# A change to a kernel

A Trainium2 kernel in raw Bass. Each change is traced through the code before it is run; then its result is given, and at the end why.

## The inputs

From the reference program:

~~~python
kernel_name = 'mk_metaformer_d2_conv_nchw128_0a6681'
~~~

The reference program's inputs, by name, type and shape:

~~~text
x: float32 [2, 128, 64, 64]
L0_conv_b1_offw: float32 [2, 128, 1, 1]
L0_conv_b1_offb: float32 [2]
L0_conv_b1_modw: float32 [1, 128, 1, 1]
L0_conv_b1_modb: float32 [1]
L0_conv_b1_regw: float32 [256, 128, 1, 1]
L0_conv_b1_gng: float32 [256]
L0_conv_b1_gnb: float32 [256]
L0_conv_b2_offw: float32 [2, 128, 1, 1]
L0_conv_b2_offb: float32 [2]
L0_conv_b2_modw: float32 [1, 128, 1, 1]
L0_conv_b2_modb: float32 [1]
L0_conv_b2_regw: float32 [256, 128, 1, 1]
L0_conv_b2_gng: float32 [256]
L0_conv_b2_gnb: float32 [256]
L0_conv_b3_offw: float32 [18, 128, 3, 3]
L0_conv_b3_offb: float32 [18]
L0_conv_b3_modw: float32 [9, 128, 3, 3]
L0_conv_b3_modb: float32 [9]
L0_conv_b3_regw: float32 [256, 128, 3, 3]
L0_conv_b3_gng: float32 [256]
L0_conv_b3_gnb: float32 [256]
L0_conv_b4_offw: float32 [98, 128, 7, 7]
L0_conv_b4_offb: float32 [98]
L0_conv_b4_modw: float32 [49, 128, 7, 7]
L0_conv_b4_modb: float32 [49]
L0_conv_b4_regw: float32 [256, 128, 7, 7]
L0_conv_b4_gng: float32 [256]
L0_conv_b4_gnb: float32 [256]
L0_conv_pool_w: float32 [256, 128, 1, 1]
L0_conv_pool_gng: float32 [256]
L0_conv_pool_gnb: float32 [256]
L0_conv_fuse_w: float32 [128, 1280, 1, 1]
L0_conv_fuse_gng: float32 [128]
L0_conv_fuse_gnb: float32 [128]
L0_ffn_router_w: float32 [128, 8]
L0_ffn_router_b: float32 [8]
L0_ffn_expert_w: float32 [8, 128, 128]
L0_ffn_expert_b: float32 [8, 128]
L1_conv_in_proj_w: float32 [512, 128]
L1_conv_dwconv_w: float32 [512, 1, 5, 5]
L1_conv_conv1d_w: float32 [256, 1, 4]
L1_conv_conv1d_b: float32 [256]
L1_conv_x_proj_w: float32 [40, 256]
L1_conv_dt_proj_w: float32 [256, 8]
L1_conv_dt_proj_b: float32 [256]
L1_conv_A_log: float32 [256, 16]
L1_conv_D: float32 [256]
L1_conv_out_proj_w: float32 [128, 256]
L1_conv_ca_fc1_w: float32 [16, 256]
L1_conv_ca_fc2_w: float32 [256, 16]
L1_conv_sa_conv_w: float32 [1, 2, 7]
L1_ffn_gate_w: float32 [64, 128]
L1_ffn_gate_b: float32 [64]
L1_ffn_weight1: float32 [64, 129, 512]
L1_ffn_weight2: float32 [64, 513, 128]
~~~

## The kernel

This version passes the check below. Parts that the changes do not touch are left out, as marked.

~~~python
from contextlib import ExitStack
import numpy as np
import concourse.bass as bass
from concourse import mybir
ALU = mybir.AluOpType
ACT = mybir.ActivationFunctionType
F32 = mybir.dt.float32
I32 = mybir.dt.int32
AX_X = mybir.AxisListType.X
P = 128
B = 2
H = W = 64
L = H * W
N = B * L
TILE = 128
TILES = N // TILE
TPG = 4
GROUPS = TILES // TPG
GPB = GROUPS // B
SPAN = TPG * TILE
O = 256
HALVES = O // P
BRANCHES = [("b4", 7), ("b3", 3), ("b1", 1), ("b2", 1)]
# ... lines 24 to 34 left out
    def __init__(self, eng, sem, base=0):
        self.eng, self.sem, self.base, self.n = eng, sem, base, 0
# ... lines 37 to 39 left out
    def settle(self):
        self.eng.wait_ge(self.sem, self.base + self.n)
# ... lines 42 to 46 left out
def tools(nc, ctx, tag):
    held = []
    ctx.callback(lambda: RETIRED.extend(held))
    def sb(name, shape, dt=F32):
        return ctx.enter_context(nc.sbuf_tensor(f"{tag}_{name}", shape, dt))
    def pb(name, shape, dt=F32):
        return ctx.enter_context(nc.psum_tensor(f"{tag}_{name}", shape, dt))
    def sem(name):
        held.append(nc.alloc_semaphore(f"{tag}_{name}"))
        return held[-1]
    return sb, pb, sem
def make_identity(nc, ident):
    with ExitStack() as ctx:
        _, _, sem = tools(nc, ctx, "id")
        filled = sem("filled")
        block = ctx.enter_context(nc.Block())
        @block.gpsimd
        def _(pool):
            nc.gpsimd.memset(ident[:], 0.0).then_inc(filled, 1)
            pool.wait_ge(filled, 1)
            nc.gpsimd.affine_select(out=ident[:], in_=ident[:], compare_op=ALU.not_equal, fill=1.0, base=0,
                                    pattern=[[-1, P]], channel_multiplier=1).then_inc(filled, 1)
            pool.wait_ge(filled, 2)
def layer_norm(nc, tag, ident, x_dram, tok_sb, eps, chan_at=None):
    with ExitStack() as ctx:
        sb, pb, sem = tools(nc, ctx, tag)
# ... lines 73 to 82 left out
        loaded = [sem(f"loaded{s}") for s in range(2)]
        turned = sem("turned")
# ... lines 85 to 92 left out
        steps = sem("steps")
        PER = 3 * TPG + 1
        block = ctx.enter_context(nc.Block())
        @block.sync
        def _(sp):
            for s in range(2):
                sp.dma_start(x_in[s][:], x_dram[0, :, s * SPAN:(s + 1) * SPAN]).then_inc(loaded[s], 16)
            for b in range(B):
                with sp.Fori(0, GPB // 2 - (1 if b == 0 else 0)) as i:
                    for s in range(2):
                        gl = 2 * i + s + (2 if b == 0 else 0)
                        g = b * GPB + gl
                        sp.wait_ge(turned, g - 1)
                        sp.dma_start(x_in[s][:], x_dram[b, :, bass.ds(gl * SPAN, SPAN)]).then_inc(loaded[s], 16)
# ... lines 107 to 164 left out
        def _(pool):
            if tok_sb is None:
                return
            pool.sem_inc(kept, 2)
            with pool.Fori(0, GROUPS // 2) as i:
                for s in range(2):
                    g = 2 * i + s
                    pool.wait_ge(normed, g + 1)
                    nc.gpsimd.tensor_copy(tok_sb[:, bass.ds(g * TPG, TPG), :], nrm[s][:]).then_inc(kept, 1)
            pool.wait_ge(kept, 2 + GROUPS)
# ... lines 175 to 234 left out
        sb, pb, sem = tools(nc, ctx, "ln0")
# ... lines 236 to 246 left out
        cleared = sem("cleared")
        x_loaded = [sem(f"x_loaded{s}") for s in range(2)]
        turned = sem("turned")
# ... lines 250 to 257 left out
        steps = sem("steps")
        PER = 3 * TPG + 1
        block = ctx.enter_context(nc.Block())
# ... lines 261 to 330 left out
        def _(pool):
            nc.gpsimd.memset(zeros[:], 0.0).then_inc(cleared, 1)
            nc.gpsimd.memset(t.xpad, 0.0).then_inc(cleared, 1)
            pool.sem_inc(kept, 2)
            with pool.Fori(0, GROUPS // 2) as i:
                for s in range(2):
                    g = 2 * i + s
                    pool.wait_ge(normed, g + 1)
                    nc.gpsimd.tensor_copy(t.tok[:, bass.ds(g * TPG, TPG), :], nrm[s][:]).then_inc(kept, 1)
            pool.wait_ge(kept, 2 + GROUPS)
# ... lines 341 to 392 left out
        sb, pb, sem = tools(nc, ctx, "df")
# ... lines 394 to 421 left out
        cleared = sem("cleared")
        loaded = t.loaded
# ... lines 424 to 435 left out
        steps = sem("steps")
# ... lines 437 to 445 left out
        summed = sem("summed")
        turned = sem("turned")
# ... lines 448 to 453 left out
        block = ctx.enter_context(nc.Block())
        c3, c1 = 3 * TAPS_OF[0], 3 * (TAPS_OF[0] + TAPS_OF[1])
        conv_taps = sorted(((ky, kx) for kx in range(KMAX) for ky in range(KMAX)), key=lambda t: t == (HALO, HALO))
        def group_loop(eng, unit, after=lambda g, ring, tap: None):
# ... lines 458 to 486 left out
            def settle(b, gl, br):
                sp.wait_ge(stored[br], (b * GPB + gl + 1) * (16 * HALVES))
                sp.sem_inc(y_free, 1)
# ... lines 490 to 528 left out
        def _(pool):
            def unit(g, ring, use, tap, slot, pair):
                n = g * TAPS + tap
                pool.wait_ge(summed, n + 1)
                pool.wait_ge(listed, n + 1)
                pool.sem_inc(fetch, 1)
                for j in range(TPG):
                    nc.gpsimd.indirect_dma_start(
                        corners[slot][:, j].rearrange("p v c -> p (v c)"), None, table,
                        bass.IndirectOffsetOnAxis(ap=rows[slot][:, j:j + 1], axis=0)).then_inc(gathered[slot], 16)
            pool.wait_ge(t.written, 16 * (BORDER_PUTS + B * IMAGE_PUTS))
            group_loop(pool, unit)
# ... lines 541 to 861 left out
        sb, pb, sem = tools(nc, ctx, tag)
# ... lines 863 to 870 left out
        steps = sem("steps")
# ... lines 872 to 874 left out
        block = ctx.enter_context(nc.Block())
        @block.tensor
        def _(pe):
            nc.tensor.matmul(ps[0][:, 0:cols], average[:], mean[:], start=True, stop=True).then_inc(averaged, 1)
            nc.tensor.matmul(ps[1][:, 0:cols], average[:], var[:], start=True, stop=True).then_inc(averaged, 1)
            pe.wait_ge(squared, 1)
            nc.tensor.matmul(ps[2][:, 0:cols], average[:], apart[:], start=True, stop=True).then_inc(averaged, 1)
        @block.scalar
        def _(act):
            act.wait_ge(spread, 1)
            nc.scalar.activation(std[:], gvar[:], ACT.Sqrt, bias=eps_sb[:]).then_inc(rooted, 1)
# ... lines 886 to 913 left out
        sb, pb, sem = tools(nc, ctx, "mx")
# ... lines 915 to 952 left out
        loaded = sem("loaded")
        cleared = sem("cleared")
        placed = sem("placed")
        x_loaded = [sem(f"x_loaded{r}") for r in range(RING)]
        active = sem("active")
# ... lines 958 to 982 left out
        steps = sem("steps")
        block = ctx.enter_context(nc.Block())
        def cols(g):
            return slice(g * SPAN, (g + 1) * SPAN)
# ... lines 987 to 1018 left out
        def _(pool):
            for g in range(GROUPS):
                pool.wait_ge(x_loaded[g % RING], 16 * (g // RING + 1))
                pool.wait_ge(active, g + 1)
                nc.gpsimd.tensor_tensor(x[g % RING][:], x[g % RING][:], fused[:, cols(g)], ALU.add).then_inc(x_ready, 1)
# ... lines 1024 to 1302 left out
def fuse(nc, d, ident, y_dram, stats_sb, mean_sb, x_dram, out_dram, norm_sb):
    with ExitStack() as ctx:
        sb, pb, sem = tools(nc, ctx, "fu")
# ... lines 1306 to 1332 left out
            loaded = sem2("loaded")
            steps = sem2("steps")
# ... lines 1335 to 1337 left out
            def _(sp):
                for dst, src in ((average, "average16"), (average_f, "average8"), (pool_w, "pool_w"),
                                 (fuse_w, "fuse_w"), (gamma, "gn_gamma"), (beta, "gn_beta"),
                                 (gamma_f, "fuse_gamma"), (beta_f, "fuse_beta")):
                    sp.dma_start(dst[:], d[src]).then_inc(loaded, 16)
                sp.wait_ge(loaded, 16 * 8)
            @block.tensor
            def _(pe):
                pe.wait_ge(loaded, 16 * 8)
                for h in range(HALVES):
                    nc.tensor.matmul(ps[:, h * B:(h + 1) * B], pool_w[:, h * P:(h + 1) * P], mean_sb[:],
                                     start=True, stop=True).then_inc(product, 1)
# ... lines 1350 to 1369 left out
        with ExitStack() as c2:
# ... lines 1371 to 1375 left out
            part = sem2("part")
            part_kept = sem2("part_kept")
            loaded = [sem2(f"loaded{s}") for s in range(2)]
            active = sem2("active")
# ... lines 1380 to 1384 left out
            def _(sp):
                sp.sem_inc(multiplied, 2)
                for b in range(B):
                    with sp.Fori(0, GPB // 2) as i:
                        for s in range(2):
                            gl = 2 * i + s
                            g = b * GPB + gl
                            sp.wait_ge(multiplied, g + 1)
                            for t in range(TERMS):
                                br, h = t // HALVES, t % HALVES
                                sp.dma_start(y_in[s][t][:], y_dram[br][b, h, :, bass.ds(gl * SPAN, SPAN)])\
                                    .then_inc(loaded[s], 16)
            @block.scalar
            def _(act):
# ... lines 1399 to 1407 left out
                for b in range(B):
                    with act.Fori(0, GPB // 2) as i:
                        for s in range(2):
# ... lines 1411 to 1413 left out
                            for t in range(TERMS):
                                c = column(b, t // HALVES, t % HALVES)
                                nc.scalar.activation(y_in[s][t][:], y_in[s][t][:], ACT.Relu,
                                                     bias=shift[:, c:c + 1], scale=scale[:, c:c + 1])\
                                    .then_inc(active, 1)
                            act.wait_ge(multiplied, g + 3)
                            nc.scalar.activation(fused[:, bass.ds(g * SPAN, SPAN)], fuse_ps[s][:], ACT.Identity,
                                                 bias=pooled_part[:, b:b + 1]).then_inc(fused_done, 1)
# ... lines 1422 to 1438 left out
            def _(dve):
                with dve.Fori(0, GROUPS) as g:
                    dve.wait_ge(fused_done, g + 3)
                    nc.vector.bn_stats(stats_f[:, bass.ds(g, 1), :].rearrange("p g k -> p (g k)"),
                                       fused[:, bass.ds(g * SPAN, SPAN)]).then_inc(counted, 1)
                dve.wait_ge(counted, GROUPS)
                for b in range(B):
                    nc.vector.bn_aggr(mv[:], stats_f[:, b * GPB:(b + 1) * GPB, :].rearrange("p g k -> p (g k)"))\
                        .then_inc(counted, 1)
                    dve.wait_ge(counted, GROUPS + 3 * b + 1)
                    nc.vector.tensor_copy(mean_f[:, b:b + 1], mv[:, 0:1]).then_inc(counted, 1)
                    nc.vector.tensor_copy(var_f[:, b:b + 1], mv[:, 1:2]).then_inc(counted, 1)
                    dve.wait_ge(counted, GROUPS + 3 * b + 3)
# ... lines 1452 to 1455 left out
        sb, _, sem = tools(nc, ctx, "st")
# ... lines 1457 to 1459 left out
        self.bias = sb("bias", [1, COLS])
# ... lines 1461 to 1463 left out
        self.loaded = sem("loaded")
# ... lines 1465 to 1475 left out
ZX = 2 * DI // P
# ... lines 1477 to 1479 left out
STATES = 16
DT_RANK = 8
CONV1 = 4
SPATIAL = 7
PE_TAPS = 8
POOL_TAPS = 7
def project_and_filter(nc, d, ident, norm_sb, u_dram, total_sb, peak_sb, ztotal_sb, zpeak_sb):
# ... lines 1487 to 1498 left out
    with ExitStack() as ctx:
        sb, pb, sem = tools(nc, ctx, "dw")
# ... lines 1501 to 1511 left out
        loaded = sem("loaded")
        cleared = sem("cleared")
# ... lines 1514 to 1522 left out
        turned = sem("turned")
        totalled = sem("totalled")
        peaked = sem("peaked")
        steps = sem("steps")
        block = ctx.enter_context(nc.Block())
# ... lines 1528 to 1538 left out
        def _(sp):
            sp.dma_start(in_w[:], d["in_w"]).then_inc(loaded, 16)
            sp.dma_start(dw_w[:], d["dw_w"]).then_inc(loaded, 16)
            for m in range(CHUNKS):
                blk, b, c = item(m)
                sp.wait_ge(filtered, m + 1)
                sp.dma_start(u_dram[blk, b, :, c * SPAN:(c + 1) * SPAN], u[m % 4][:]).then_inc(stored[m % 4], 16)
            for s in range(4):
                sp.wait_ge(stored[s], 16 * (CHUNKS // 4))
# ... lines 1548 to 1565 left out
        def _(pe):
# ... lines 1567 to 1575 left out
            def convolve(m):
# ... lines 1577 to 1581 left out
                for k, tap in enumerate(pe_taps):
                    ins = nc.tensor.matmul(conv_ps[m % 4][:], diag[blk % 2][:, k, :], rows_at(m, *tap),
                                           start=(k == 0), stop=(k == PE_TAPS - 1))
                ins.then_inc(conv_done, 1)
            def turn(m):
# ... lines 1587 to 1593 left out
                for j in range(TPG):
                    ins = nc.tensor.transpose(turn_ps[m % 2][:, j, :], u[m % 4][:, j * TILE:(j + 1) * TILE], ident[:])
# ... lines 1596 to 1607 left out
        def _(act):
# ... lines 1609 to 1632 left out
            def add_up(m):
# ... lines 1634 to 1642 left out
                for j in range(TPG):
                    at = b * (TILES // B) + c * TPG + j
                    ins = nc.scalar.activation(junk[m % 2][:, j * P:(j + 1) * P], turn_ps[m % 2][:, j, :], ACT.Copy,
# ... lines 1646 to 1661 left out
        def _(dve):
# ... lines 1663 to 1671 left out
            for first in range(0, CHUNKS, 2):
                both = (first, first + 1)
# ... lines 1674 to 1708 left out
def attention(nc, d, ident, total_sb, peak_sb, ztotal_sb, zpeak_sb, conv1_sb, zs_dram, gate_dram):
    RED = DI // 16
    with ExitStack() as ctx:
        sb, pb, sem = tools(nc, ctx, "at")
# ... lines 1713 to 1718 left out
        both = sb("both", [RED, B])
# ... lines 1720 to 1728 left out
        loaded = sem("loaded")
        steps = sem("steps")
# ... lines 1731 to 1740 left out
        summed = sem("summed")
        gate_done = sem("gate_done")
        block = ctx.enter_context(nc.Block())
        half = SPATIAL // 2
        @block.sync
        def _(sp):
            for dst, src in ((fc1, d["fc1"]), (fc2, d["fc2"]), (conv1_w, d["conv1_w"]),
                             (spatial_w, d["spatial_w"].partition_broadcast(TILES))):
                sp.dma_start(dst[:], src).then_inc(loaded, 16)
# ... lines 1750 to 1752 left out
            sp.dma_start(sides[:, half + L:], zeros[:]).then_inc(written, 16)
# ... lines 1754 to 1760 left out
            for k in range(2):
                for b in range(B):
                    t0 = b * (TILES // B)
                    at = zs_dram[k, b]
                    src = bass.AP(tensor=at.tensor, offset=at.offset, ap=[[P, TILES // B], [1, P + SPATIAL - 1]])
                    sp.dma_start(window[t0:t0 + TILES // B, k, :], src).then_inc(windowed, 16)
# ... lines 1767 to 1770 left out
        def _(pe):
# ... lines 1772 to 1781 left out
            for h in range(HALVES):
                m = nc.tensor.matmul(ps[1][:, h * B:(h + 1) * B], fc2[:, h * P:(h + 1) * P], both[:],
# ... lines 1784 to 1786 left out
        def _(act):
            act.wait_ge(zturned, 2)
            for k in range(2):
                nc.scalar.activation(rows[:, k, :], ps[2 + k][0:TILES, 0:P], ACT.Copy).then_inc(rows_done, 1)
            act.wait_ge(product, 1)
            nc.scalar.activation(hidden[:].rearrange("p k b -> p (k b)"), ps[0][0:RED, 0:2 * B],
                                 ACT.Silu).then_inc(hidden_done, 1)
            act.wait_ge(product, 2)
            nc.scalar.activation(channel[:].rearrange("p h b -> p (h b)"), ps[1][:, 0:HALVES * B],
                                 ACT.Sigmoid).then_inc(channel_done, 1)
            act.wait_ge(summed, 2 * SPATIAL)
            nc.scalar.activation(gate[:], acc[:], ACT.Sigmoid).then_inc(gate_done, 1)
        @block.vector
        def _(dve):
            v = nc.vector
            own = Tally(dve, steps)
            v.memset(zeros[:], 0.0).then_inc(zready, 1)
            own.done(v.tensor_tensor(zmean[:], ztotal_sb[:, 0, :], ztotal_sb[:, 1, :], ALU.add))
# ... lines 1805 to 1807 left out
            for h in range(HALVES):
                own.done(v.tensor_reduce(pooled[:, h, 0, :], total_sb[:, h], AX_X, ALU.add))
                own.done(v.tensor_reduce(pooled[:, h, 1, :], peak_sb[:, h], AX_X, ALU.max))
            own.settle()
            v.tensor_scalar(pooled[:, :, 0, :], pooled[:, :, 0, :], 1.0 / L, None, ALU.mult).then_inc(pool_done, 1)
            dve.wait_ge(hidden_done, 1)
            v.tensor_tensor(both[:], hidden[:, 0, :], hidden[:, 1, :], ALU.add).then_inc(both_done, 1)
            dve.wait_ge(channel_done, 1)
            dve.wait_ge(loaded, 16 * 4)
            for h in range(HALVES):
                for b in range(B):
                    own.done(v.tensor_scalar(conv1_sb[:, h, b, :], conv1_w[:, h, :], channel[:, h, b:b + 1], None,
                                             ALU.mult))
            dve.wait_ge(windowed, 16 * 2 * B)
            for n in range(2 * SPATIAL):
                k, tap = n // SPATIAL, n % SPATIAL
                src = window[:, k, tap:tap + P]
                if n == 0:
                    v.tensor_scalar(acc[:], src, spatial_w[:, 0:1], None, ALU.mult).then_inc(summed, 1)
                else:
                    dve.wait_ge(summed, n)
# ... lines 1829 to 1887 stand in the diff
        one = sb("one", [P, 1])
        low = [sb(f"low{s}", [BC + DT_RANK, SPAN]) for s in range(2)]
# ... lines 1890 to 1902 stand in the diff
        kept = sem("kept")
        stored = [sem(f"stored{s}") for s in range(2)]
        spread = sem("spread")
        valued = sem("valued")
        exped = sem("exped")
        logged = sem("logged")
        bounded = sem("bounded")
        stepped = sem("stepped")
        driven = sem("driven")
        turned = sem("turned")
        turn_kept = sem("turn_kept")
        steps = sem("steps")
        block = ctx.enter_context(nc.Block())
        def cols(c):
# ... lines 1917 to 1925 stand in the diff
            for s in range(2):
# ... lines 1927 to 1936 stand in the diff
                m.then_inc(lowered, 1)
            def widen(c):
                pe.wait_ge(kept, c + 1)
                if c >= 1:
                    pe.wait_ge(valued, 4 * c)
# ... lines 1942 to 1944 left out
            def turn(c):
# ... lines 1946 to 1948 left out
                pe.wait_ge(driven, HALVES * (c + 1))
                for q in range(2):
                    if c >= 1:
                        pe.wait_ge(turn_kept, 2 * (c - 1) + q + 1)
                    for j in range(2):
                        at = (2 * q + j) * TILE
                        for h in range(HALVES):
                            t = nc.tensor.transpose(dut_ps[q][:, j, h * P:(h + 1) * P], du[c % 2][:, h, at:at + TILE],
                                                    ident[:])
                    t.then_inc(turned, 1)
# ... lines 1959 to 1961 left out
            for c in range(GPB):
                if c + 1 < GPB:
                    widen(c + 1)
                if c + 2 < GPB:
                    project(c + 2)
# ... lines 1967 to 1974 stand in the diff
                    act.wait_ge(spread, HALVES * (c - 1))
                    act.wait_ge(turned, 2 * (c - 1))
                    act.wait_ge(stored[c % 2], 16 * (c // 2))
                nc.scalar.activation(low[c % 2][:], low_ps[0:BC + DT_RANK, :], ACT.Copy).then_inc(kept, 1)
            def soften(c):
                s = c % 2
                if c >= 2:
                    act.wait_ge(stepped, HALVES * (c - 1))
                for h in range(HALVES):
                    act.wait_ge(spread, HALVES * c + h + 1)
                    nc.scalar.activation(v_sb[s][h][:], delta_ps[h][:], ACT.Identity,
                                         bias=bias[:, h:h + 1]).then_inc(valued, 1)
                    nc.scalar.activation(e_sb[s][h][:], delta_ps[h][:], ACT.Abs,
                                         bias=bias[:, h:h + 1]).then_inc(valued, 1)
# ... lines 1989 to 1991 left out
                for h in range(HALVES):
                    act.wait_ge(exped, HALVES * c + h + 1)
                    nc.scalar.activation(ln_sb[s][h][:], e_sb[s][h][:], ACT.Ln, bias=one[:]).then_inc(logged, 1)
            def keep_turned(c):
                for q in range(2):
# ... lines 1997 to 2006 stand in the diff
                keep_turned(c)
                if c + 2 < GPB:
                    soften(c + 2)
            nc.scalar.activation(bt_sb[:], bt_ps[:], ACT.Copy).then_inc(turn_kept, 1)
            act.wait_ge(turn_kept, 2 * GPB + 1)
        @block.vector
        def _(dve):
            v = nc.vector
# ... lines 2015 to 2024 stand in the diff
                        dve.wait_ge(steps, own.n - 1)
                        own.done(v.scalar_tensor_tensor(out=poly[h][:], in0=poly[h][:], scalar=term,
                                                        in1=e_sb[s][h][:], op0=ALU.add, op1=ALU.mult))
                for h in both:
                    v.tensor_scalar(large[h][:], e_sb[s][h][:], LIMIT, None, ALU.is_ge).then_inc(bounded, 1)
                for h in both:
                    dve.wait_ge(logged, HALVES * c + h + 1)
                    dve.wait_ge(bounded, HALVES * c + h + 1)
                    dve.wait_ge(steps, own.n - 1)
                    own.done(v.copy_predicated(poly[h][:], large[h][:], ln_sb[s][h][:]))
                for h in both:
# ... lines 2036 to 2049 stand in the diff
    CHUNKS = L // CHUNK
    LANES = STATES * HALVES
    RING = 4
    with ExitStack() as ctx:
        sb, pb, sem = tools(nc, ctx, tag)
        a_log = sb("a_log", [P, HALVES, STATES])
# ... lines 2056 to 2065 left out
        loaded = sem("loaded")
# ... lines 2067 to 2069 left out
        turned = sem("turned")
# ... lines 2071 to 2077 left out
        block = ctx.enter_context(nc.Block())
# ... lines 2079 to 2087 left out
        def _(sp):
            sp.dma_start(a_log[:], d["a_log"]).then_inc(loaded, 16)
            def fetch(ch, n, s):
                k = ch * STATES + n
                sp.wait_ge(read_done, k * HALVES + 2)
                row = c_dram[b, bass.ds(n, 1), ch * CHUNK:(ch + 1) * CHUNK]
                sp.dma_start(c_row[s][:], row.broadcast_to([P, CHUNK])).then_inc(c_loaded[s], 16)
            for ch in range(CHUNKS):
                states(sp, ch, fetch)
        @block.scalar
        def _(act):
# ... lines 2099 to 2101 left out
            def prepare(ch, n, s):
                k = ch * STATES + n
                act.wait_ge(turned, k * HALVES + 2)
                for j in range(TPC):
                    t = ch * TPC + j
                    nc.scalar.activation(product[s][:, j, :], dut_sb[:, t, :], ACT.Copy,
                                         scale=bt_sb[:, t, bass.ds(n, 1)]).then_inc(multiplied, 1)
# ... lines 2109 to 2116 left out
        def _(pool):
            pool.sem_inc(read_done, RING)
            def weigh(ch, n, s):
                k = ch * STATES + n
                pool.wait_ge(c_loaded[s], k * 8 + (16 - 8 * s))
                for h in range(HALVES):
                    u = k * HALVES + h
                    pool.wait_ge(scanned, u + 1 + RING)
                    pool.wait_ge(added, u + 1)
                    nc.gpsimd.tensor_tensor(read[2 * s + h][:], state[2 * s + h][:], c_row[s][:],
                                            ALU.mult).then_inc(read_done, 1)
            for ch in range(CHUNKS):
                states(pool, ch, weigh)
        @block.vector
        def _(dve):
# ... lines 2132 to 2140 left out
            def keep_y(ch, h):
                dve.wait_ge(added, ((ch + 1) * STATES - 1) * HALVES + h + 1 + RING)
                v.tensor_copy(dut_sb[:, ch * TPC:(ch + 1) * TPC, h * P:(h + 1) * P], y_ps[h][:]).then_inc(y_kept, 1)
            def advance(ch, n, s):
                k = ch * STATES + n
                for h in range(HALVES):
                    u = k * HALVES + h
                    dve.wait_ge(decayed, u + 1)
                    dve.wait_ge(turned, u + 1 + RING)
                    dve.wait_ge(read_done, u + 1)
                    dve.wait_ge(carried, u + 1)
                    v.tensor_tensor_scan(out=state[2 * s + h][:], data0=decay[2 * s + h][:], data1=drive_ps[h][:],
                                         initial=carry[:, bass.ds(n, 1), h], op0=ALU.mult,
                                         op1=ALU.add).then_inc(scanned, 1)
# ... lines 2155 to 2210 left out
def gate_and_project(nc, tag, d, b, ident, xs_sb, yt_sb, u_dram, gate_dram, x_dram, out_dram):
    with ExitStack() as ctx:
        sb, pb, sem = tools(nc, ctx, tag)
# ... lines 2214 to 2222 left out
        loaded = [sem(f"loaded{s}") for s in range(2)]
        x_loaded = [sem(f"x_loaded{s}") for s in range(3)]
        weighed = sem("weighed")
        active = sem("active")
        turned = sem("turned")
# ... lines 2228 to 2230 left out
        summed = sem("summed")
        stored = [sem(f"stored{s}") for s in range(3)]
        block = ctx.enter_context(nc.Block())
        def cols(c):
            return slice(c * SPAN, (c + 1) * SPAN)
        @block.sync
        def _(sp):
# ... lines 2238 to 2247 left out
            def store(c):
                sp.wait_ge(summed, c + 1)
                sp.dma_start(out_dram[b, :, cols(c)], x[c % 3][:]).then_inc(stored[c % 3], 16)
# ... lines 2251 to 2261 left out
        def _(dve):
# ... lines 2263 to 2268 left out
            def mix(c):
                s = c % 2
                dve.wait_ge(turned, c + 1)
                if c >= 2:
                    dve.wait_ge(product, c - 1)
                for h in range(HALVES):
                    v.scalar_tensor_tensor(out=gated[s][:, h, :], in0=xs_sb[:, h, cols(c)], scalar=skip[:, h:h + 1],
                                           in1=y_ps[s][:, h, :], op0=ALU.mult, op1=ALU.add).then_inc(skipped, 1)
                dve.wait_ge(active, c + 1)
                dve.wait_ge(skipped, HALVES * (c + 1))
                v.tensor_tensor(gated[s][:], z[s][:], gated[s][:], ALU.mult).then_inc(mixed, 1)
            def finish(c):
                dve.wait_ge(product, c + 1)
                dve.wait_ge(x_loaded[c % 3], 16 * (c // 3 + 1))
                v.tensor_tensor(x[c % 3][:], x[c % 3][:], out_ps[c % 2][:], ALU.add).then_inc(summed, 1)
# ... lines 2284 to 2293 left out
        def _(act):
            for c in range(GPB):
                s = c % 2
                act.wait_ge(weighed, c + 1)
                nc.scalar.activation(z[s][:], z[s][:], ACT.Silu).then_inc(active, 1)
        @block.tensor
        def _(pe):
            pe.wait_ge(w_loaded, 32)
            def turn(c):
# ... lines 2303 to 2308 left out
                t.then_inc(turned, 1)
            def project(c):
                s = c % 2
                pe.wait_ge(mixed, c + 1)
                if c >= 2:
                    pe.wait_ge(summed, c - 1)
# ... lines 2315 to 2324 left out
def convolutions(nc, d, ident, x2, x3):
    def scratch(name, shape):
        return nc.dram_tensor(name, shape, F32, kind="Internal").ap()
    y_dram = [scratch(f"y_{n}", [B, HALVES, P, L]) for n, _ in BRANCHES]
    u_dram = scratch("u", [ZX, B, P, L])
    zs_dram = scratch("zs", [2, B, L + SPATIAL - 1])
    gate_dram = scratch("gate", [B, L])
    c_dram = scratch("c", [B, STATES, L])
    with ExitStack() as ctx:
        sb, _, _ = tools(nc, ctx, "l1")
        conv1_sb = sb("conv1", [P, HALVES, B, CONV1])
# ... lines 2336 to 2338 left out
        with ExitStack() as c1:
            sb1, _, _ = tools(nc, c1, "l1a")
# ... lines 2341 to 2346 left out
            sweep(nc)
            project_and_filter(nc, d, ident, norm_sb, u_dram, total_sb, peak_sb, ztotal_sb, zpeak_sb)
            attention(nc, d, ident, total_sb, peak_sb, ztotal_sb, zpeak_sb, conv1_sb, zs_dram, gate_dram)
        for b in range(B):
            sweep(nc)
# ... lines 2352 to 2364 stand in the diff
SPECIALISTS = 64
HIDDEN = 512
HCH = HIDDEN // P
EPG = 4
EGROUPS = SPECIALISTS // EPG
# ... lines 2370 to 2373 left out
def choose(nc, d, ident, norm_sb, tok_sb, chosen, pooled_sb, w1, w2, w_loaded):
    with ExitStack() as ctx:
        sb, pb, sem = tools(nc, ctx, "ch")
        gate_w = sb("gate_w", [P, B, P])
        gate_b = sb("gate_b", [P, 1])
        prob = sb("prob", [P, L])
        taken = sb("taken", [P, L])
# ... lines 2381 to 2387 left out
        cleared = sem("cleared")
        loaded = sem("loaded")
# ... lines 2390 to 2393 left out
        steps = sem("steps")
        picked = sem("picked")
        turned = sem("turned")
# ... lines 2397 to 2399 left out
        block = ctx.enter_context(nc.Block())
        TPI = TILES // B
        @block.gpsimd
        def _(pool):
            nc.gpsimd.memset(gate_w[:], 0.0).then_inc(cleared, 1)
        @block.sync
        def _(sp):
            sp.wait_ge(cleared, 1)
            for b in range(B):
                rows = slice(b * SPECIALISTS, (b + 1) * SPECIALISTS)
                sp.dma_start(gate_w[:, b, rows], d["gate_w"]).then_inc(loaded, 16)
                sp.dma_start(gate_b[rows, :], d["gate_b"]).then_inc(loaded, 16)
            for s in range(WSLOTS):
                expert_weights(sp, d, w1, w2, w_loaded, s, s)
        @block.tensor
        def _(pe):
            pe.wait_ge(loaded, 16 * 2 * B)
            with pe.Fori(0, GPB // 2) as i:
                for s in range(2):
                    c = 2 * i + s
                    pe.wait_ge(kept, c + 1)
                    for b in range(B):
                        m = nc.tensor.matmul(logit_ps[s][:], gate_w[:, b, :],
                                             norm_sb[:, bass.ds(b * L + c * SPAN, SPAN)],
# ... lines 2424 to 2426 left out
            for t in range(TPI + 1):
                if t < TPI:
                    if t >= 2:
                        pe.wait_ge(turn_kept, t - 1)
                    nc.tensor.transpose(turn_ps[t % 2][:, 0:P], chosen[:, t * TILE:(t + 1) * TILE],
                                        ident[:]).then_inc(turned, 1)
# ... lines 2433 to 2441 left out
        def _(act):
            act.wait_ge(loaded, 16 * 2 * B)
            act.sem_inc(kept, 2)
            with act.Fori(0, GPB // 2) as i:
                for s in range(2):
                    c = 2 * i + s
                    act.wait_ge(product, c + 1)
                    nc.scalar.activation(prob[:, bass.ds(c * SPAN, SPAN)], logit_ps[s][:], ACT.Identity,
                                         bias=gate_b[:]).then_inc(kept, 1)
            act.wait_ge(peaked, 1)
            nc.scalar.activation(prob[:], prob[:], ACT.Exp, bias=peak[:], accum_out=total[:]).then_inc(exped, 1)
            for t in range(TPI):
                act.wait_ge(turned, t + 1)
# ... lines 2455 to 2482 left out
def specialists(nc, d, ident, pooled_sb, back_sb, w1, w2, w_loaded):
    ROWS = B * EPG
    with ExitStack() as ctx:
        sb, pb, sem = tools(nc, ctx, "sx")
# ... lines 2487 to 2496 left out
        cleared = sem("cleared")
# ... lines 2498 to 2500 left out
        turned = sem("turned")
        active = sem("active")
# ... lines 2503 to 2505 left out
        block = ctx.enter_context(nc.Block())
        TURNS = EGROUPS // WSLOTS
        @block.sync
        def _(sp):
            for b in range(B):
                sp.dma_start(bias1[b * EPG:(b + 1) * EPG], d["b1"].rearrange("(g e) h -> e g h", e=EPG))\
                    .then_inc(bias_loaded, 16)
                sp.dma_start(bias2[b:b + 1, :], d["b2"].rearrange("(o e) c -> o (e c)", o=1)).then_inc(bias_loaded, 16)
            with sp.Fori(0, TURNS - 1) as i:
                for s in range(WSLOTS):
                    g = (i + 1) * WSLOTS + s
                    sp.wait_ge(second_done, g - WSLOTS + 1)
                    expert_weights(sp, d, w1, w2, w_loaded, g, s)
        @block.gpsimd
        def _(pool):
            pool.wait_ge(cleared, B + 1)
            for g in range(EGROUPS):
                pool.wait_ge(out_done, g + 3)
                for b in range(B):
                    at = b * SPECIALISTS + g * EPG
                    nc.gpsimd.dma_start(back_sb[b][at:at + EPG, :], out_sb[g % 2][b:b + 1, :]
                                        .rearrange("o (e c) -> o e c", c=P)).then_inc(given[g % 2], 16)
            for s in range(2):
                pool.wait_ge(given[s], 16 * B * (EGROUPS // 2))
# ... lines 2530 to 2592 left out
        def _(act):
            act.sem_inc(active, 2)
            for g in range(EGROUPS):
                s = g % 2
                act.wait_ge(turned, g + 1)
                if g >= 2:
                    act.wait_ge(second_done, g - 1)
                nc.scalar.activation(hid[s][:].rearrange("p j r -> p (j r)"), turn_ps[s][:, 0:HCH * ROWS],
                                     ACT.Gelu).then_inc(active, 1)
def give_back(nc, chosen, back_sb, x_dram, out_dram):
    with ExitStack() as ctx:
        sb, pb, sem = tools(nc, ctx, "gb")
        x = [sb(f"x{s}", [P, 2 * SPAN]) for s in range(4)]
        ps = [pb(f"ps{s}", [P, 2, SPAN]) for s in range(4)]
        loaded = [sem(f"loaded{s}") for s in range(4)]
        product = sem("product")
        summed = sem("summed")
        stored = sem("stored")
        block = ctx.enter_context(nc.Block())
        PARTS = L // (2 * SPAN)
# ... lines 2613 to 2632 left out
        def _(pe):
            for b in range(B):
                for q in range(PARTS):
                    n = b * PARTS + q
                    if n >= 4:
                        pe.wait_ge(summed, n - 3)
                    for k in range(2):
                        at = (2 * q + k) * SPAN
                        m = nc.tensor.matmul(ps[n % 4][:, k, :], back_sb[b][:], chosen[:, at:at + SPAN],
                                             start=True, stop=True)
                    m.then_inc(product, 1)
        @block.vector
        def _(dve):
            for n in range(B * PARTS):
                dve.wait_ge(loaded[n % 4], 16 * (n // 4 + 1))
                dve.wait_ge(product, n + 1)
                nc.vector.tensor_tensor(x[n % 4][:], x[n % 4][:], ps[n % 4][:].rearrange("p k n -> p (k n)"),
                                        ALU.add).then_inc(summed, 1)
def layer1_ffn(nc, d, ident, x3, out):
    with ExitStack() as ctx:
        sb, _, sem = tools(nc, ctx, "l1f")
# ... lines 2654 to 2672 left out
        sb, _, _ = tools(nc, ctx, "main")
        ident = sb("ident", [P, P])
# ... lines 2675 to 2688 left out
    for _, k in BRANCHES:
# ... lines 2690 to 2695 left out
def laid_out(i):
# ... lines 2697 to 2699 left out
    for name, key in (("b4", "ow4"), ("b3", "ow3"), ("b1", "ow1"), ("b2", "ow2")):
        cols = conv_columns(i[f"{c}{name}_offw"], i[f"{c}{name}_modw"])
# ... lines 2702 to 2764 left out
~~~

## The check

Each version is built for the chip and then run in the instruction-level simulator with its race detector on. The run must end, and the outputs must be finite and agree with the reference within bounds. A version can fail by a data race, a semaphore race, a deadlock, NaN or inf, wrong values, a read of memory that it has not written, or a refusal by the build. The simulator fills memory that was never written with NaN and refuses most reads of bytes that still belong to an earlier tile. The race detector takes semaphore waits and drains, with what follows from them, as order. Queue order serves between TensorE's matmuls and transposes, except in the row-tile case below; on another engine it does not order a compute instruction's write after an earlier compute instruction's read, whatever the distance. It also counts as data races, when nothing orders them, two engines on one PSUM bank and 32-partition quadrant, reads included; two matmuls from different row tiles of one tiling mode into one bank and quadrant; and two Pool instructions in which different Q7 cores both read or both write the same 16 partitions, the cores being counted from each operand's start partition. A wait on an engine's compute instruction covers its earlier compute instructions. Most reads of SBUF or PSUM bytes last written under another tensor's name are refused, padding included.

## Change 1, to the kernel above

~~~diff
--- before.py
+++ after.py
@@ -1829,59 +1829,16 @@
                     v.scalar_tensor_tensor(out=acc[:], in0=src, scalar=spatial_w[:, n:n + 1], in1=acc[:],
                                            op0=ALU.mult, op1=ALU.add).then_inc(summed, 1)
             own.settle()
-def causal(nc, tag, d, b, u_dram, conv1_sb, xs_sb):
-    with ExitStack() as ctx:
-        sb, _, sem = tools(nc, ctx, tag)
-        u = [sb(f"u{h}", [P, CONV1 - 1 + L]) for h in range(HALVES)]
-        bias = sb("bias", [P, HALVES])
-        loaded = [sem(f"loaded{h}") for h in range(HALVES)]
-        cleared = sem("cleared")
-        steps = sem("steps")
-        summed = sem("summed")
-        active = sem("active")
-        PARTS = 4
-        LP = L // PARTS
-        block = ctx.enter_context(nc.Block())
-        @block.sync
-        def _(sp):
-            for h in range(HALVES):
-                sp.dma_start(u[h][:, CONV1 - 1:], u_dram[h, b]).then_inc(loaded[h], 16)
-            sp.dma_start(bias[:], d["conv1_b"]).then_inc(loaded[0], 16)
-        @block.vector
-        def _(dve):
-            for h in range(HALVES):
-                nc.vector.memset(u[h][:, 0:CONV1 - 1], 0.0).then_inc(cleared, 1)
-            dve.wait_ge(cleared, HALVES)
-            n = 0
-            for h in range(HALVES):
-                dve.wait_ge(loaded[h], 32 if h == 0 else 16)
-                for k in range(CONV1):
-                    for q in range(PARTS):
-                        src = u[h][:, q * LP + k:q * LP + k + LP]
-                        dst = xs_sb[:, h, q * LP:(q + 1) * LP]
-                        w = conv1_sb[:, h, b, k:k + 1]
-                        if k == 0:
-                            ins = nc.vector.tensor_scalar(dst, src, w, None, ALU.mult)
-                        else:
-                            dve.wait_ge(steps, n - PARTS + 1)
-                            ins = nc.vector.scalar_tensor_tensor(out=dst, in0=src, scalar=w, in1=dst,
-                                                                 op0=ALU.mult, op1=ALU.add)
-                        ins.then_inc(steps, 1)
-                        n += 1
-        @block.scalar
-        def _(act):
-            act.wait_ge(loaded[0], 32)
-            for h in range(HALVES):
-                for q in range(PARTS):
-                    act.wait_ge(steps, h * CONV1 * PARTS + (CONV1 - 1) * PARTS + q + 1)
-                    part = xs_sb[:, h, q * LP:(q + 1) * LP]
-                    nc.scalar.activation(part, part, ACT.Silu, bias=bias[:, h:h + 1]).then_inc(active, 1)
-def step_sizes(nc, tag, d, b, ident, xs_sb, delta_sb, dut_sb, bt_sb, c_dram):
+def filter_and_steps(nc, tag, d, b, ident, u_dram, conv1_sb, xs_sb, delta_sb, dut_sb, bt_sb, c_dram):
     SERIES = (1.0 / 5, -1.0 / 4, 1.0 / 3, -1.0 / 2, 1.0)
     LIMIT = 2.0 ** -5
     BC = 2 * STATES
+    PARTS = 4
+    LP = L // PARTS
     with ExitStack() as ctx:
         sb, pb, sem = tools(nc, ctx, tag)
+        u = [sb(f"u{h}", [P, CONV1 - 1 + L]) for h in range(HALVES)]
+        conv_b = sb("conv_b", [P, HALVES])
         xproj = sb("xproj", [P, HALVES, BC + DT_RANK])
         dtproj = sb("dtproj", [BC + DT_RANK, DI])
         bias = sb("bias", [P, HALVES])
@@ -1890,13 +1847,17 @@
         v_sb = [[sb(f"v{s}_{h}", [P, SPAN]) for h in range(HALVES)] for s in range(2)]
         e_sb = [[sb(f"e{s}_{h}", [P, SPAN]) for h in range(HALVES)] for s in range(2)]
         ln_sb = [[sb(f"ln{s}_{h}", [P, SPAN]) for h in range(HALVES)] for s in range(2)]
-        poly = [sb(f"poly{h}", [P, SPAN]) for h in range(HALVES)]
+        poly = [pb(f"poly{h}", [P, SPAN]) for h in range(HALVES)]
         large = [sb(f"large{h}", [P, SPAN], I32) for h in range(HALVES)]
         du = [sb(f"du{s}", [P, HALVES, SPAN]) for s in range(2)]
         low_ps = pb("low_ps", [P, SPAN])
         delta_ps = [pb(f"delta_ps{h}", [P, SPAN]) for h in range(HALVES)]
         dut_ps = [pb(f"dut_ps{s}", [P, 2, DI]) for s in range(2)]
         bt_ps = pb("bt_ps", [P, TILES // B, STATES])
+        u_loaded = [sem(f"u_loaded{q}") for q in range(PARTS)]
+        cleared = sem("cleared")
+        tapped = sem("tapped")
+        active = sem("active")
         loaded = sem("loaded")
         one_set = sem("one_set")
         lowered = sem("lowered")
@@ -1917,9 +1878,17 @@
             return slice(c * SPAN, (c + 1) * SPAN)
         @block.sync
         def _(sp):
+            def load_u(q):
+                for h in range(HALVES):
+                    sp.dma_start(u[h][:, CONV1 - 1 + q * LP:CONV1 - 1 + (q + 1) * LP],
+                                 u_dram[h, b, :, q * LP:(q + 1) * LP]).then_inc(u_loaded[q], 16)
+            load_u(0)
+            sp.dma_start(conv_b[:], d["conv1_b"]).then_inc(loaded, 16)
             sp.dma_start(xproj[:], d["xproj"]).then_inc(loaded, 16)
             sp.dma_start(dtproj[BC:, :], d["dtproj"]).then_inc(loaded, 16)
             sp.dma_start(bias[:], d["dt_b"]).then_inc(loaded, 16)
+            for q in range(1, PARTS):
+                load_u(q)
             for c in range(GPB):
                 sp.wait_ge(kept, c + 1)
                 sp.dma_start(c_dram[b, :, cols(c)], low[c % 2][STATES:BC, :]).then_inc(stored[c % 2], 16)
@@ -1927,10 +1896,11 @@
                 sp.wait_ge(stored[s], 16 * (GPB // 2))
         @block.tensor
         def _(pe):
-            pe.wait_ge(loaded, 16 * 3)
+            pe.wait_ge(loaded, 16 * 4)
             def project(c):
                 if c >= 1:
                     pe.wait_ge(kept, c)
+                pe.wait_ge(active, HALVES * (c * SPAN // LP + 1))
                 for h in range(HALVES):
                     m = nc.tensor.matmul(low_ps[0:BC + DT_RANK, :], xproj[:, h, :], xs_sb[:, h, cols(c)],
                                          start=(h == 0), stop=(h == HALVES - 1))
@@ -1967,8 +1937,13 @@
                 turn(c)
         @block.scalar
         def _(act):
-            act.wait_ge(loaded, 16 * 3)
+            act.wait_ge(loaded, 16 * 4)
             act.wait_ge(one_set, 1)
+            def silu(q):
+                for h in range(HALVES):
+                    act.wait_ge(tapped, (q + 1) * CONV1 * HALVES - HALVES + h + 1)
+                    part = xs_sb[:, h, q * LP:(q + 1) * LP]
+                    nc.scalar.activation(part, part, ACT.Silu, bias=conv_b[:, h:h + 1]).then_inc(active, 1)
             def keep_low(c):
                 act.wait_ge(lowered, c + 1)
                 if c >= 2:
@@ -1997,10 +1972,13 @@
                     act.wait_ge(turned, 2 * c + q + 1)
                     at = c * TPG + 2 * q
                     nc.scalar.activation(dut_sb[:, at:at + 2, :], dut_ps[q][:], ACT.Copy).then_inc(turn_kept, 1)
+            silu(0)
             keep_low(0)
             soften(0)
             keep_low(1)
             soften(1)
+            for q in range(1, PARTS):
+                silu(q)
             for c in range(GPB):
                 if c + 2 < GPB:
                     keep_low(c + 2)
@@ -2015,10 +1993,30 @@
             both = range(HALVES)
             own = Tally(dve, steps)
             v.memset(one[:], 1.0).then_inc(one_set, 1)
+            for h in both:
+                v.memset(u[h][:, 0:CONV1 - 1], 0.0).then_inc(cleared, 1)
+            dve.wait_ge(cleared, HALVES)
+            n = 0
+            for q in range(PARTS):
+                dve.wait_ge(u_loaded[q], 16 * HALVES)
+                for k in range(CONV1):
+                    for h in both:
+                        src = u[h][:, q * LP + k:q * LP + k + LP]
+                        dst = xs_sb[:, h, q * LP:(q + 1) * LP]
+                        w = conv1_sb[:, h, b, k:k + 1]
+                        if k == 0:
+                            ins = v.tensor_scalar(dst, src, w, None, ALU.mult)
+                        else:
+                            dve.wait_ge(tapped, n - HALVES + 1)
+                            ins = v.scalar_tensor_tensor(out=dst, in0=src, scalar=w, in1=dst, op0=ALU.mult, op1=ALU.add)
+                        ins.then_inc(tapped, 1)
+                        n += 1
             for c in range(GPB):
                 s = c % 2
                 for h in both:
                     dve.wait_ge(exped, HALVES * c + h + 1)
+                    if c >= 1:
+                        dve.wait_ge(stepped, HALVES * (c - 1) + h + 1)
                     own.done(v.tensor_scalar(poly[h][:], e_sb[s][h][:], SERIES[0], SERIES[1], ALU.mult, ALU.add))
                 for term in (0.0, *SERIES[2:]):
                     for h in both:
@@ -2036,14 +2034,18 @@
                     dve.wait_ge(steps, own.n - 1 + h)
                     v.scalar_tensor_tensor(out=delta_sb[:, h, cols(c)], in0=v_sb[s][h][:], scalar=0.0,
                                            in1=poly[h][:], op0=ALU.max, op1=ALU.add).then_inc(stepped, 1)
+                own.settle()
+            dve.wait_ge(stepped, HALVES * GPB)
+        @block.gpsimd
+        def _(pool):
+            for c in range(GPB):
                 if c >= 2:
-                    dve.wait_ge(turned, 2 * (c - 1))
-                for h in both:
-                    dve.wait_ge(stepped, HALVES * c + h + 1)
-                    v.tensor_tensor(du[s][:, h, :], delta_sb[:, h, cols(c)], xs_sb[:, h, cols(c)],
-                                    ALU.mult).then_inc(driven, 1)
-                own.settle()
-            dve.wait_ge(driven, HALVES * GPB)
+                    pool.wait_ge(turned, 2 * (c - 1))
+                for h in range(HALVES):
+                    pool.wait_ge(stepped, HALVES * c + h + 1)
+                    nc.gpsimd.tensor_tensor(du[c % 2][:, h, :], delta_sb[:, h, cols(c)], xs_sb[:, h, cols(c)],
+                                            ALU.mult).then_inc(driven, 1)
+            pool.wait_ge(driven, HALVES * GPB)
 CHUNK = 1024
 TPC = CHUNK // TILE
 def scan(nc, tag, d, b, ident, delta_sb, dut_sb, bt_sb, c_dram):
@@ -2352,13 +2354,13 @@
             with ExitStack() as c1:
                 sb1, _, _ = tools(nc, c1, f"l1i{b}")
                 xs_sb = sb1("xs", [P, HALVES, L])
-                causal(nc, f"ca{b}", d, b, u_dram, conv1_sb, xs_sb)
                 dut_sb = sb1("dut", [P, TILES // B, DI])
                 with ExitStack() as c2:
                     sb2, _, _ = tools(nc, c2, f"l1s{b}")
                     delta_sb = sb2("delta", [P, HALVES, L])
                     bt_sb = sb2("bt", [P, TILES // B, STATES])
-                    step_sizes(nc, f"ss{b}", d, b, ident, xs_sb, delta_sb, dut_sb, bt_sb, c_dram)
+                    filter_and_steps(nc, f"ss{b}", d, b, ident, u_dram, conv1_sb, xs_sb, delta_sb, dut_sb, bt_sb,
+                                     c_dram)
                     scan(nc, f"sc{b}", d, b, ident, delta_sb, dut_sb, bt_sb, c_dram)
                 gate_and_project(nc, f"gp{b}", d, b, ident, xs_sb, dut_sb, u_dram, gate_dram, x2, x3)
     sweep(nc)
~~~

### Trace

1. The diff in order.
 - `causal` goes. `step_sizes` becomes `filter_and_steps`, with SBUF `u[0..1]` and `conv_b`.
 - `poly` moves from `sb` to `pb`. New semaphores are `u_loaded[0..3]`, `cleared`, `tapped` and `active`.
 - sync: `load_u(q)` is added, and `conv_b` is a fourth DMA on `loaded`.
 - tensor: `loaded` wait becomes 64; `project` gains a wait on `active`.
 - scalar: `loaded` wait becomes 64; `silu(q)` is placed before `keep_low(0)` and after `soften(1)`.
 - vector: pad memsets, the four-tap filter over `xs_sb`, and a `stepped` wait before `poly` is rewritten. The `du` product and its waits leave.
 - gpsimd: the `du` product, with waits on `turned` and `stepped`.
 - caller: one call in place of two.

2. PSUM space. SPAN = 512, so one `[P, SPAN]` fp32 tensor is 2 KiB, one bank. `low_ps` takes 1, `delta_ps` 2, `dut_ps` 2 (each 2*256 = 512 fp32), `bt_ps` 1 (32*16 = 512) and `poly` 2. The sum is 8 of 8. The printed enclosing contexts in `convolutions` take only `sb`. It fits exactly, with no bank shared.

3. SBUF space per partition. `xs`, `dut` and `delta` are 32768 each and `bt` is 2048, giving 100352. `u` is 2*4099*4 = 32792; `v`, `e`, `ln` and `du` are 8192 each (32768); `large` and `low` are 4096 each. That makes 174104 plus small tiles, against about 212992. Some outer tensors are not printed, but about 38 KB remains for them.

4. Is `poly` legal in PSUM? The Trainium skill's PSUM page requires 4-byte writes and at most one PSUM tensor input per VectorE instruction. `tensor_scalar` reads `e_sb` and writes fp32 `poly`. The series step has `in0=poly`, `in1=e_sb`, one PSUM input. `copy_predicated` takes `large` and `ln_sb` from SBUF. The last step has `in0=v_sb`, `in1=poly`. Only VectorE touches these banks, so no other engine can collide there. GpSimd gets `du`, `delta_sb` and `xs_sb`, all SBUF.

5. Loads. `loaded` receives `conv_b`, `xproj`, `dtproj` and `bias`: 4*16 = 64, and both waits say `16 * 4`. `u_loaded[q]` receives two DMAs, 32, and the wait is `16 * HALVES` = 32. Each wait needs its full total, so a partial set of completions cannot satisfy it.

6. Filter reads. LP = 1024. For q=0, k=0 the source is columns 0..1023, and k=3 gives 3..1026. `load_u(0)` fills 3..1026; columns 0..2 come from the memset, waited by `cleared` 2. For q=1 the columns are 1024..2050: 1024..1026 come from load 0, already waited, and the rest from load 1. For q=3 the last column is 3*1024+3+1023 = 4098, the end of `u`. Every byte is written first.

7. Filter accumulation. Instruction n alternates h. At n=2 (k=1, h=0) the wait is `tapped` ≥ 1, so instruction 0 is complete. At n=3 it is ≥ 2. At q=1, k=1, h=0, n=10, it is ≥ 9, covering instruction 8. At n=31 it is ≥ 30, covering 29. Each in-place read therefore waits for the write two instructions back on the same half.

8. Silu. `silu(0)` waits `tapped` ≥ 8-2+0+1 = 7, then 8: instruction 6 is k=3, h=0 and 7 is k=3, h=1. `silu(3)` waits 31 and 32. VectorE never returns to a finished part, so the in-place ScalarE write has no rival. `conv_b` is behind `loaded` 64.

9. `project(c)` waits `HALVES * (c * SPAN // LP + 1)`: c=0 and 1 give 2, c=2 and 3 give 4, c=7 gives 2*(3+1) = 8. `active` increments in part order, two per part, so each chunk read is behind its part. TensorE reads of part 0 during silu on part 1 touch different columns.

10. Can the new orders form a cycle? VectorE finishes all 32 filter instructions with waits only on DMAs and itself. ScalarE does `silu(0)`, then `keep_low(0)` needs `project(0)`, which needs `active` 2. `soften(1)` needs `widen(1)`, issued in trip c=0 ahead of `project(2)`. `project(2)` needs `active` 4, from `silu(1)` after `soften(1)`, whose needs precede it on TensorE. The prologue of the TensorE loop is left out, but it is unchanged. Then `turn(0)` needs `driven` 2, from GpSimd on `stepped` 2, from VectorE on `exped` and `logged` of chunk 0, issued in `soften(0)`. ScalarE's `keep_low(2)` wants `turned` 2, which follows. The middle and last trips repeat this with larger counts, and no cycle appears.

11. The removed VectorE `stepped` waits protected `poly` reuse. Now chunk c waits `HALVES * (c - 1) + h + 1`: c=1, h=0 gives 1, h=1 gives 2; c=7, h=1 gives 14. The last reader of that half is complete. `large` and `copy_predicated` of the earlier chunk are covered by `own.settle()`, which stays. `soften(c)` for c ≥ 2 still waits `stepped` ≥ `HALVES * (c - 1)`, the end of chunk c-2 in that slot, so `v_sb`, `e_sb` and `ln_sb` are free.

12. Is GpSimd's read of `xs_sb` ordered after silu, with only `stepped` waited? The chain is `active` to `project(c)`, to `lowered`, `kept`, `widen(c)`, `spread`, ScalarE's `exped`, VectorE's wait, `stepped`, GpSimd. Each link is a semaphore wait, so the silu of that part precedes. `delta_sb` comes directly from `stepped`.

13. `du[c % 2]` reuse. At c=2 GpSimd waits `turned` ≥ 2, both halves of `turn(0)`; at c=7 it waits 12, through `turn(5)`. TensorE waits `driven` ≥ 2*(c+1) before reading. Two GpSimd writes of one slot are separated through those waits, and operands all start at partition 0, so each Q7 core stays on its own partitions.

14. Block end. GpSimd waits `driven` 16, VectorE `stepped` 16 and ScalarE `turn_kept`; `silu(3)` is behind `project(6)` and `project(7)`. The caller passes names matching the new signature, with `dut_sb` allocated earlier. Nothing is left pending on a released tensor.

15. Weighing. The riskiest new access is GpSimd's `xs_sb` read, closed transitively by `pool.wait_ge(stepped, HALVES * c + h + 1)`; next is the `poly` rewrite, closed by its `stepped` wait. PSUM is exactly full but not exceeded. No fault was found, so the forecast is that the version passes; the residual risk is unprinted outer allocations.

Verdict before the run: it passes the check (chance of passing: 88 in 100).

### Result

The version passed the check. It also gave the right result on a Trainium2 chip.

## Why change 1 passed

A near version failed with a data race:

~~~text
RaceCondition: Single-core race (core 0)
WRITE(ss0_poly0) without proper synchronization with prior op READ(ss0_poly0) which is DVE instruction #9217, but this WRITE is only synchronized with DVE instructions through #9216.
Prior Instruction I-51167 : DVE TensorScalarPtr wait:S[ss0_steps]>=11 out=[dt.float32@l1s0_delta_set:[[8192, 128], [1, 512]]] in=[dt.float32@ss0_v0_0_set:[[512, 128], [1, 512]], 0, dt.float32@ss0_poly0_set:[[512, 128], [1, 512]]] op0=AluOpType.max reverse0=False op1=AluOpType.add reverse1=False apply_transpose=False is_tensor_scalar_addr=False is_scalar_tensor_tensor=True is_tensor_tensor_scan=False negate_second_output=False  update:S[ss0_stepped]++1
[cut]
~~~

From that version to this one:

~~~diff
--- before.py
+++ after.py
@@ -2016,4 +2016,6 @@
                 for h in both:
                     dve.wait_ge(exped, HALVES * c + h + 1)
+                    if c >= 1:
+                        dve.wait_ge(stepped, HALVES * (c - 1) + h + 1)
                     own.done(v.tensor_scalar(poly[h][:], e_sb[s][h][:], SERIES[0], SERIES[1], ALU.mult, ALU.add))
                 for term in (0.0, *SERIES[2:]):
~~~

The likeliest place to break was the reuse of `poly[h]` on VectorE from one chunk to the next. Each chunk ends with the `scalar_tensor_tensor` that reads `poly[h]` and increments `stepped`, not `steps`, so `own.settle()` does not cover it. In the old code VectorE itself ran `dve.wait_ge(stepped, HALVES * c + h + 1)` before the `du` product. That wait went to GpSimd with the product. The new `dve.wait_ge(stepped, HALVES * (c - 1) + h + 1)` restores the order: at c=1, h=0 it asks for 1, the final read of `poly[0]` in chunk 0.

The near version lacks only this wait. Its message names I-51167, DVE instruction #9217, which waits `ss0_steps` >= 11, reads `ss0_poly0` and increments `ss0_stepped`. Per chunk `steps` counts 2 + 8 + 2 = 12, so h=0 waits 11 in chunk 0. `own.settle()` at 12 reaches only the last `copy_predicated`, likely #9216. The writer's line is cut; likely it is chunk 1's `tensor_scalar` into `poly[0]`.

The deciding rule is the check's: outside TensorE, queue order does not order a compute instruction's write after an earlier compute instruction's read. GpSimd's new reads of `delta_sb` and `xs_sb` follow its own `stepped` waits; the filter, silu and projection accesses follow `u_loaded`, `tapped` and `active` waits. The chip run of this version was correct; no chip run of the near version is shown.

The trace in hindsight. The forecast was right. Step 11 decided it: it saw that the removed `stepped` waits protected `poly`, and its counts (1 and 2 at c=1, 14 at c=7, h=1) recompute correctly.

Step 14 is false in "`silu(3)` is behind `project(6)` and `project(7)`": those two wait for `active` >= 8, so they come after `silu(3)`.

Step 12's chain to `spread` and `exped` passes through left-out lines of `widen` and `soften` without saying so. Step 10 assumed the left-out TensorE prologue. Step 3 could not add unprinted outer tensors. The pass settles the space doubt and shows no deadlock in the run.

To carry over. When work moves from one engine to another, list the waits that move with it and check which later writes on the old engine relied on them, especially where the last reader counts on a different semaphore from the one that the settle waits on.
